# A change to a kernel

A Trainium2 kernel in raw Bass. Each change is traced through the code before it is run; then its result is given, and at the end why.

## The inputs

From the reference program:

~~~python
kernel_name = 'mk_seq_postln_d1_jaxref_r8_20e676'
_drawn_inputs = setup_inputs
def setup_inputs(seed: int=0):
    np.random.seed(seed)
    _w = jnp.asarray
    def _L0_attn_setup():
        import jax, jax.numpy as jnp
        import numpy as np
        N_HEAD = 32
        ROPE_BASE = 10000.0
        def _rope_cos_sin(T, n_elem, dtype):
            theta = 1.0 / ROPE_BASE ** (jnp.arange(0, n_elem, 2, dtype=dtype) / n_elem)
            seq_idx = jnp.arange(T, dtype=dtype)
            idx_theta = jnp.outer(seq_idx, theta)
            idx_theta2 = jnp.concatenate([idx_theta, idx_theta], axis=-1)
            return (jnp.cos(idx_theta2), jnp.sin(idx_theta2))
        def _apply_rope(x, cos, sin):
            d2 = x.shape[-1] // 2
            rot = jnp.concatenate([-x[..., d2:], x[..., :d2]], axis=-1)
            return x * cos + rot * sin
        key = jax.random.key(seed)
        k1, k2, k3, k4 = jax.random.split(key, 4)
        B, T, C = (1, 256, 512)
        s_in = 1.0 / np.sqrt(C)
        return {'x': jax.random.normal(k1, (B, T, C), jnp.float32), 'w_attn': jax.random.normal(k2, (3 * C, C), jnp.float32) * s_in, 'w_proj': jax.random.normal(k3, (C, C), jnp.float32) * s_in, 'adapter_wte': jax.random.normal(k4, (10, C), jnp.float32), 'gating': jnp.ones((1,), jnp.float32)}
    _L0_attn_in = _L0_attn_setup()
    def _L0_ffn_setup():
        import jax, jax.numpy as jnp
        import numpy as np
        TOP_K = 2
        SCALING = 32.0 / 64.0
        key = jax.random.key(seed)
        ks = jax.random.split(key, 6)
        Bsz, S, Din, Dout, R, E = (4, 256, 512, 512, 64, 16)
        x = jax.random.normal(ks[0], (Bsz, S, Din), dtype=jnp.float32)
        base_w = jax.random.normal(ks[1], (Dout, Din), dtype=jnp.float32) * 0.02
        base_b = jax.random.normal(ks[2], (Dout,), dtype=jnp.float32) * 0.02
        A = jax.random.normal(ks[3], (R, Din), dtype=jnp.float32) * (1.0 / np.sqrt(Din))
        B = jax.random.normal(ks[4], (E, Dout, R), dtype=jnp.float32) * 0.02
        router_w = jax.random.normal(ks[5], (E, Din), dtype=jnp.float32) * 0.02
        return {'x': x, 'base_w': base_w, 'base_b': base_b, 'A': A, 'B': B, 'router_w': router_w}
    _L0_ffn_in = _L0_ffn_setup()
    _d = {'L0_attn_x': _L0_attn_in['x'], 'L0_attn_w_attn': _L0_attn_in['w_attn'], 'L0_attn_w_proj': _L0_attn_in['w_proj'], 'L0_attn_adapter_wte': _L0_attn_in['adapter_wte'], 'L0_attn_gating': _L0_attn_in['gating'], 'L0_ffn_base_w': _L0_ffn_in['base_w'], 'L0_ffn_base_b': _L0_ffn_in['base_b'], 'L0_ffn_A': _L0_ffn_in['A'], 'L0_ffn_B': _L0_ffn_in['B'], 'L0_ffn_router_w': _L0_ffn_in['router_w']}
    _x0 = _d['L0_attn_x']
    _d['L0_attn_x'] = jax.random.normal(jax.random.fold_in(jax.random.key(seed), 1), (2, 1024, 512), dtype=_x0.dtype)
    del _x0
    return _d
def setup_inputs(seed=0):
    import zlib
    import numpy as np
    out = dict(_drawn_inputs(seed))
    spreads = {}
    factors = {'L0_ffn_base_b': 3.179}
    for name, (base, spread) in spreads.items():
        noise = np.random.default_rng([zlib.crc32(name.encode()), seed]).standard_normal(out[name].shape)
        drawn = base * np.exp(spread * noise) if base else spread * noise
        out[name] = jnp.asarray(drawn.astype(out[name].dtype))
    for name, factor in factors.items():
        out[name] = (out[name] * factor).astype(out[name].dtype)
    return out
~~~

## The kernel

This version passes the check below. Parts that the changes do not touch are left out, as marked.

~~~python
from contextlib import ExitStack
import concourse.bass as bass
from concourse import mybir
F32 = mybir.dt.float32
F32R = mybir.dt.float32r
I32 = mybir.dt.int32
ALU = mybir.AluOpType
ACT = mybir.ActivationFunctionType
AX = mybir.AxisListType
NB, T, C, H = 2, 1024, 512, 32
HD = C // H
J = 10
E, R = 16, 64
P = 128
CC = C // P
TT = 512
NTT = T // TT
BANK = 512
HG = 4
GB = H // HG
G = NB * GB
QT = T // P
PARTS = 2
TERMS = [(0, 0), (1, 0), (0, 1)]
KR = len(TERMS) * HD
KX = KR + 2
HALF = P // 2
NEG = -3.0e38
VW = 32
# ... lines 30 to 32 left out
HEAD = {"y_added": 2, "unit_full": 4, "unit_read": 8, "roped": 2, "part_low": 2,
        "value_read": 2, "adapter_shifted": 2, "x_high": 2, "x_low": 2, "pst0": 16, "pst1": 16}
# ... lines 35 to 45 left out
NMB = len(MAX_BANKS)
NMX = HG * NMB
LEAD = 8
ROWS_LAG = 2
NORM_LAG = 3
NORM = [(0, 4), (4, 4)]
STEPS = [(0, 0), (0, 3), (0, 1), (0, 2)] + [(1, kb) for kb in (0, 7, 1, 6, 2, 5, 3, 4)]
NS = len(STEPS)
LAST_STEP = [max(n for n in range(NS) if STEPS[n][0] == hf) for hf in range(2)]
SCORE_BANKS = HG * NS
SCORE_BUFS, MAX_BUFS, PT_BUFS = 3, 4, 6
DIAGONAL = [n for n in range(NS) if STEPS[n][1] // 4 == STEPS[n][0]]
def queries(st):
    hf, kb = STEPS[st]
# ... lines 60 to 62 left out
def max_of(w):
    pr, r = divmod(w, 2 * NMB)
# ... lines 65 to 82 left out
SLOTS = NMX + 3
def place_slots():
    first, norm_at, calc_at, rows_at, slot, tiles = [], [], None, None, 0, 0
    for c in range(SCORE_BANKS):
# ... lines 87 to 90 left out
        for _ in range(PAIRS_AT.count(c)):
# ... lines 92 to 96 left out
            slot, tiles = slot + 2, tiles + 2
    assert slot == SLOTS and tiles == NMX
    return first + [SLOTS], norm_at, calc_at, rows_at
FIRST, NORM_AT, CALC_AT, ROWS_AT = place_slots()
# ... lines 101 to 104 left out
    if slot in NORM_AT:
# ... lines 106 to 112 left out
def use_of(g, slot):
    return USE0[g] + sum(held(g, n) for n in range(slot))
def norm_use(g, i):
    if i == 0:
        return use_of(g, NORM_AT[1])
    return use_of(g + 1, NORM_AT[0]) if g + 1 < G else USE0[G]
NORM_USES = [norm_use(_g, i) for _g in range(G) for i in range(len(NORM))]
# ... lines 120 to 126 stand in the diff
Y_BANK, PROJ_BANK, X_BANK, ROUTER_BANK, FF_BANK = 3, 4, 5, 2, (7, 6)
CW = [("w_projT", 0), ("base_wT", 0), ("B_T", 0), ("B_T", CC)]
def runs(pick):
    out, r = [], 0
    while r < len(TERMS):
# ... lines 132 to 134 left out
        out.append((r, n, TERMS[r][pick]))
        r += n
    return out
LOADS = 2 * (len(runs(0)) + len(runs(1)))
SOFT_ORDER = [(0, 0), (1, 0), (0, 1), (2, 0), (1, 1), (3, 0), (2, 1), (3, 1)]
SOFT_STEPS = (1, 4)
# ... lines 141 to 146 stand in the diff
    with eng.Fori(0, NTC // 2 - 3) as i:
        for k in range(2):
# ... lines 149 to 151 left out
def build(nc, d):
    with ExitStack() as ctx:
        def sem(name):
            return ctx.enter_context(nc.semaphore(name))
        def psum(name, cols, dt=F32):
            return ctx.enter_context(nc.psum_tensor(name, [P, cols], dt))
        def sb(stack, name, shape, dt=F32):
            return stack.enter_context(nc.sbuf_tensor(name, shape, dt))
        q_parts = nc.dram_tensor("q_parts", (NB * H, PARTS, HD, T), F32, kind="Internal").ap()
        k_parts = nc.dram_tensor("k_parts", (NB * H, PARTS, HD, T), F32, kind="Internal").ap()
        ident = sb(ctx, "ident", [P, P])
        ones = sb(ctx, "ones", [4 * QT, P], F32R)
# ... lines 164 to 166 left out
        mneg = sb(ctx, "mneg", [P, 2, 2, 2 * QT], F32R)
# ... lines 168 to 170 left out
        with ExitStack() as a:
# ... lines 172 to 174 left out
            xh, xl = [None, None], [None, None]
# ... lines 176 to 183 stand in the diff
            gate = sb(a, "gate", [P, 1])
# ... lines 185 to 189 left out
            with ExitStack() as a0:
                at_raw = sb(a0, "at_raw", [P, CC, J])
                ath = sb(a0, "ath", [P, CC, 80], F32R)
                atl = sb(a0, "atl", [P, CC, 80], F32R)
# ... lines 194 to 208 left out
        qs, ks = [None] * 3, [None] * 3
# ... lines 210 to 212 left out
        vb = [sb(bc, f"vb{i}", [P, QT, HG, VW]) for i in range(3)]
        yts = sb(bc, "yts", [P, T])
        rden = sb(bc, "rden", [P, QT, HG])
        ynew = sb(bc, "ynew", [P, QT, HG, HD])
        yrow = [sb(bc, f"yrow{i}", [P, BANK]) for i in range(len(NORM))]
        def rows_of(buf, i, dt=F32R):
# ... lines 219 to 231 stand in the diff
            wbl = sb(c, "wbl", [P, 8, C], F32R)
            xth = [sb(c, f"xth{i}", [P, CC, P], F32R) for i in range(2)]
            xtl = [sb(c, f"xtl{i}", [P, CC, P], F32R) for i in range(2)]
            bias = sb(c, "bias", [P, C])
# ... lines 236 to 238 left out
        def half(i, dt=None):
            return bank[i // 2][:, 512 * (i % 2):512 * (i % 2) + 512]
# ... lines 241 to 252 left out
        def S(name):
            if name not in s:
                s[name] = sem(name)
            return s[name]
        def three(pe, out, lh, ll, rh, rl, first, last):
            pe.matmul(out, lh, rh, start=first, stop=False)
            pe.matmul(out, ll, rh, start=False, stop=False)
            return pe.matmul(out, lh, rl, start=False, stop=last)
        NU = 4
        NV = 12
        TILES = NB * NTT
# ... lines 264 to 267 left out
        wst = [v_flat[:, i * CC * C:(i + 1) * CC * C].rearrange("p (c n) -> p c n", c=CC) for i in range(4)]
        WEIGHTS = [(wph[:], wpl[:]), (wfh, wfl), (wbh0, wbl[:, 0:CC]), (wbh1, wbl[:, CC:])]
# ... lines 270 to 283 stand in the diff
            sp.nop().then_inc(S("pst1"), HEAD["pst1"])
            def load_w(i):
                cs_, n0 = W_PIECES[i]
                sp.dma_start(w_raw[:, cs_, n0:n0 + C], wT_d[:, cs_, n0:n0 + C]).then_inc(S(f"w{i}_ld"), 16)
# ... lines 288 to 301 left out
            def load_x(b, u, tau, hf):
                sp.wait_ge(S("x_high"), HEAD["x_high"] + 2 * tau + hf)
                sp.wait_ge(S("x_low"), HEAD["x_low"] + 2 * tau + hf)
                sp.dma_start(xs[:], xT_d[:, 2 * hf:2 * hf + 2, b * T + u * TT:b * T + (u + 1) * TT]).then_inc(S("x_ld"), 16)
            def store_unit(b, u, tau, j):
                n = 4 * tau + j
                dst = (q_parts if j < 2 else k_parts)[bass.ds(b * H + (j % 2) * 16, 16)]
                sp.wait_ge(S("part_low"), HEAD["part_low"] + n + 1)
                for r in range(PARTS):
                    for hf in range(2):
                        sp.dma_start(dst[:, r, 8 * hf:8 * hf + 8, u * TT:(u + 1) * TT],
                                     part[j % 2][:, r, hf, :].bitcast(F32)).then_inc(S(f"pst{j % 2}"), 16)
# ... lines 314 to 332 stand in the diff
                    tau = NTT * b + u
                    more = tau + 1 < TILES
# ... lines 335 to 350 stand in the diff
                name, k0 = CW[n]
                sp.dma_start(wst[n], d[name].rearrange("(c p) n -> p c n", p=P)[:, k0:k0 + CC]).then_inc(S(f"cw{n}_ld"), 16)
            def sp_group(g):
                if g + 2 < G:
                    load_group(g + 2)
                if g == SPLIT_GROUP - 1:
                    sp.wait_ge(S("v_built"), GB)
# ... lines 358 to 393 left out
        def _(gp):
# ... lines 395 to 399 left out
                gp.tensor_tensor(part[j % 2][:, 1], rope[j % 2][:], part[j % 2][:, 0], ALU.subtract).then_inc(S("part_low"), 1)
            def normalise(g, i):
                q0, nq = NORM[i]
                k = len(NORM) * g + i
                src = yrow[i][:, 0:nq * P].rearrange("p (q h e) -> p q h e", q=nq, h=HG)
# ... lines 405 to 412 left out
            def build_v(g):
                if g >= 3:
                    gp.wait_ge(S("pv_done"), NS * (g - 2))
                gp.wait_ge(S("v_set"), 6)
                gp.tensor_copy(vb[g % 3][:, :, :, 0:HD], v_all[:, g].rearrange("p q (h e) -> p q h e", e=HD)
# ... lines 418 to 431 stand in the diff
                gp.wait_ge(S("y_added"), HEAD["y_added"] + len(NORM) * GB)
                gp.tensor_copy(ytile[t].rearrange("p (g n) -> p g n", g=GB), y_all[:, 0:GB, t, :]).then_inc(S("y_tile"), 1)
            def split_proj(c_):
                gp.wait_ge(S("cw0_ld"), 16)
                gp.tensor_copy(wph[:, c_], wst[0][:, c_]).then_inc(S("wp_high"), 1)
                gp.wait_ge(S("wp_high"), c_ + 1)
                gp.tensor_tensor(wpl[:, c_], wst[0][:, c_], wph[:, c_], ALU.subtract).then_inc(S("wp_low"), 1)
# ... lines 439 to 481 left out
            drive_tiles(gp, gp_c)
        @block.scalar
        def _(act):
            act.nop().then_inc(S("value_read"), HEAD["value_read"])
            act.nop().then_inc(S("x_high"), HEAD["x_high"])
# ... lines 487 to 499 stand in the diff
                act.wait_ge(S("roped"), HEAD["roped"] + n + 1)
                act.wait_ge(S(f"pst{j % 2}"), HEAD[f"pst{j % 2}"] + 16 * 4 * (2 * tau + j // 2))
                act.copy(part[j % 2][:, 0], rope[j % 2][:]).then_inc(S("part_high"), 1)
            def evac(tau, w, out, src):
                act.wait_ge(S("value_full"), NV * tau + w + 1)
                act.copy(out, src).then_inc(S("value_read"), 1)
# ... lines 506 to 518 left out
            for b in range(NB):
                for u in range(NTT):
                    tau = NTT * b + u
                    def v_out(a_):
                        return v_all[:, bass.ds(b * GB, GB), u * 4 + a_, :]
                    def y_out(a_):
# ... lines 525 to 561 stand in the diff
                act.wait_ge(S("pv_done"), NS * g + LAST_STEP[i] + 1)
                if g > 0:
                    act.wait_ge(S("max_full"), norm_use(g - 1, i) + 1)
                act.copy(yts[:, i * BANK:(i + 1) * BANK], values_out).then_inc(S("y_copied"), 1)
            def copy_out(g, i):
                act.wait_ge(S("max_full"), norm_use(g, i) + 1)
# ... lines 568 to 570 left out
            def act_group(g):
                for c in range(SCORE_BANKS):
                    st, h = divmod(c, HG)
                    if c in norm_chunk(g):
                        back, i = NORM_OF[norm_chunk(g).index(c)]
                        if g + back >= 0:
                            copy_out(g + back, i)
                    n, k = g * SCORE_BANKS + c, NS * g + st
                    if c == copy_at(g)[0]:
                        evac_y(g, 0)
                    if c == COPY_AT[1] - SCORE_BANKS and g > 0:
                        evac_y(g - 1, 1)
                    if c == 2 * HG and g == 0:
                        for i in range(2):
                            act.wait_ge(S(f"pst{i}"), HEAD[f"pst{i}"] + 16 * 4 * TILES * 2)
                    if h == 0 and k >= PT_BUFS:
                        act.wait_ge(S("pv_done"), k - PT_BUFS + 1)
                    act.wait_ge(S("score_full"), n + 1)
                    act.activation(pt[k % PT_BUFS][:, h, 0:width(st)], half(n % SCORE_BUFS)[:, 0:width(st)],
                                   ACT.Exp, scale=float(HD) ** -0.5).then_inc(S("exp_done"), 1)
            def high_b(n):
                act.wait_ge(S(f"cw{n}_ld"), 16)
                act.wait_ge(S("score_full"), G * SCORE_BANKS)
# ... lines 594 to 598 left out
            def tile_y(t, m):
                if ahead(t - 1):
                    act.wait_ge(S("y_transposed"), t - 1)
                bb, qt = t >> 3, t & 7
# ... lines 603 to 644 left out
        def _(ve):
            ve.nop().then_inc(S("unit_read"), HEAD["unit_read"])
            ve.nop().then_inc(S("roped"), HEAD["roped"])
            ve.nop().then_inc(S("adapter_shifted"), HEAD["adapter_shifted"])
            ve.nop().then_inc(S("x_low"), HEAD["x_low"])
# ... lines 650 to 657 stand in the diff
                                 xh[m][:, 2 * hf:2 * hf + 2], ALU.subtract).then_inc(S("x_low"), 1)
            x_low(0, 0, 0)
            w_low(0)
            x_low(0, 0, 1)
            w_low(1)
# ... lines 663 to 726 left out
            def max_bank(g, w, use):
                pr, par, pieces = max_of(w)
                h = 2 * par + pr
                ve.wait_ge(S("max_full"), use + 1)
                src, m = max_out(use), g % 3
                col, last = 0, None
                for qt, k0, nk in pieces:
                    blk = src[:, col:col + nk * P]
                    if k0 + nk == qt + 1:
                        last = ve.tensor_tensor_reduce(blk, blk, cmask[:, BANK - nk * P:], 1.0, NEG, ALU.add, ALU.max,
                                                       mx[m][:, 0, h, qt:qt + 1])
                    else:
                        last = ve.tensor_reduce(mx[m][:, 1, h, qt:qt + 1], blk, AX.X, ALU.max)
                    col += nk * P
                last.then_inc(S("max_read"), 1)
            def max_rows(g, use):
                ve.wait_ge(S("max_read"), reads_before(use))
                ve.tensor_reduce(mall[:], mx[g % 3][:].rearrange("p s h q -> p (h q) s"), AX.X, ALU.max
                                 ).then_inc(S("max_joined"), 1)
                ve.wait_ge(S("max_joined"), g + 1)
                rows = mall[:].rearrange("p (a n) -> p a n", a=2)
                ve.tensor_scalar(mneg[:, :, 0], rows, -1.0, None, ALU.mult).then_inc(S("max_neg_high"), 1)
                ve.wait_ge(S("max_neg_high"), g + 1)
                ve.scalar_tensor_tensor(out=mneg[:, :, 1], in0=rows, scalar=-1.0, in1=mneg[:, :, 0],
                                        op0=ALU.mult, op1=ALU.subtract).then_inc(S("max_negated"), 1)
            def copy_rows(g, use):
                ve.wait_ge(S("max_full"), use + 1)
                ve.tensor_copy(mrow[g % 3][:], max_out(use)[0:2 * HG * QT, 0:P]
                               ).then_inc(S("max_read"), 1)
            ve.wait_ge(S("mask_ld"), 16)
            ve.wait_ge(S("max_cleared"), 4)
            for b in range(NB):
                for u in range(NTT):
                    tau = NTT * b + u
                    rotate(tau, u, 0)
# ... lines 762 to 783 stand in the diff
                k = len(NORM) * g + i
# ... lines 785 to 787 left out
                src = yrow[i][:, 0:nq * P].rearrange("p (q h e) -> p q h e", q=nq, h=HG)
# ... lines 789 to 976 left out
        def _(pe):
# ... lines 978 to 995 stand in the diff
                o = j * 256 + hf * P
                for c_ in range(CC):
# ... lines 998 to 1006 stand in the diff
                return last
# ... lines 1008 to 1020 stand in the diff
                pe.wait_ge(S("roped"), HEAD["roped"] + 4 * tau + 2)
# ... lines 1022 to 1029 stand in the diff
                                         akbd[:, hg, hf].rearrange("p h j -> p (h j)"), start=(hf == 0), stop=(hf == 1))
                last.then_inc(S("adapter_scores"), 1)
            def a_trans(tau, a_, w):
                out = v_use(tau, w)
                pe.wait_ge(S("adapter_step"), SOFT_TILE * tau + soft_before(a_, 1) + SOFT_STEPS[1])
                src = pa[a_][:].rearrange("p h j -> p (h j)")
                for i in range(4):
                    last = pe.transpose(out[0:80, i * P:(i + 1) * P], src[:, 80 * i:80 * i + 80], ident[:])
                last.then_inc(S("value_full"), 1)
            def a_out(tau, a_, w):
                out = v_use(tau, w)
                pe.wait_ge(S("value_read"), HEAD["value_read"] + NV * tau + w - 1)
                for i in range(4):
                    last = pe.matmul(out[:, i * P:(i + 1) * P], pat[a_ % 2][:, i], avbd[:, i], start=True, stop=True)
                last.then_inc(S("value_full"), 1)
            def free_bank(use):
                if use >= USE0[G - 1]:
                    pe.wait_ge(S("max_read"), reads_before(MAX_TOTAL))
                    pe.wait_ge(S("out_copied"), NORM_USES.index(use))
                elif use < NMX + 1:
                    if use >= 2:
                        pe.wait_ge(S("max_read"), use - 1)
                elif use <= NMX + MAX_BUFS:
                    pe.wait_ge(S("max_read"), NMX - 1 if (use % MAX_BUFS) != 3 else NMX + 1)
                elif use - MAX_BUFS in NORM_USES:
                    pe.wait_ge(S("out_copied"), NORM_USES.index(use - MAX_BUFS) + 1)
                else:
                    pe.wait_ge(S("max_read"), reads_before(use - MAX_BUFS) + 1)
                return max_out(use)
            def score(g, c):
                st, h = divmod(c, HG)
                (_, kb), (q0, q1) = STEPS[st], queries(st)
# ... lines 1062 to 1138 stand in the diff
                out = free_bank(norm_use(g, i))
                for q in range(nq):
                    last = pe.transpose(out[:, q * P:(q + 1) * P], yts[:, (q0 + q) * P:(q0 + q + 1) * P], ident[:])
                last.then_inc(S("max_full"), 1)
            def weighted(g, st):
# ... lines 1144 to 1150 left out
                if st in DIAGONAL:
                    pe.wait_ge(S("diag_masked"), 8 * g + DIAGONAL.index(st) + 1)
                else:
                    pe.wait_ge(S("exp_done"), g * SCORE_BANKS + HG * (st + 1))
                src = pt[(NS * g + st) % PT_BUFS]
                for h in range(HG):
                    last = pe.matmul(values_out[VW * h:VW * h + VW, q0 - hf * BANK:], vb[g % 3][:, kb, h, :],
# ... lines 1158 to 1165 stand in the diff
                            back, i = NORM_OF[NORM_AT.index(slot)]
                            trans_out(g + back, i)
                        elif slot == ROWS_AT:
# ... lines 1169 to 1175 stand in the diff
                    if g == G - 1:
                        first_tiles(c)
                    score(g, c)
                    if g > 0 and c + SCORE_BANKS in values_at(g - 1):
# ... lines 1180 to 1192 stand in the diff
                    pe.wait_ge(S("max_read"), reads_before(MAX_TOTAL))
                    pe.wait_ge(S("out_copied"), len(NORM) * (G - 1) - 1)
                if ahead(t):
                    pe.wait_ge(S("y_low"), t)
                for c_ in range(CC):
# ... lines 1198 to 1312 left out
    qk = w[:2 * C].reshape(2, 2, 16, 2, 8, C).transpose(0, 1, 3, 2, 4, 5).reshape(2 * C, C)
# ... lines 1314 to 1333 left out
~~~

## The check

Each version is built for the chip and then run in the instruction-level simulator with its race detector on. The run must end, and the outputs must be finite and agree with the reference within bounds. A version can fail by a data race, a semaphore race, a deadlock, NaN or inf, wrong values, a read of memory that it has not written, or a refusal by the build. The simulator fills memory that was never written with NaN and refuses most reads of bytes that still belong to an earlier tile.

## Change 1, to the kernel above

~~~diff
--- before.py
+++ after.py
@@ -120,7 +120,11 @@
 def reads_before(use):
     return use - sum(n < use for n in NORM_USES)
 NTC = NB * QT
-EARLY = (16, 26)
+EARLY = (14, 20)
+EARLY_AT = [[(1, 1), (1, 3), (2, 1), (2, 2), (3, 0), (3, 1), (3, 3)], [(1, 1), (1, 2), (1, 3)]]
+LATE_AT = [(2, 1), (2, 3), (3, 1), (3, 3)]
+LEAD_FIRST = 2
+LEAD_CHUNKS = [2, 4]
 Y_AT = [0, 7]
 PROJ_AT = [(6, 12, 19, 20), (25, 29, 33, 35)]
 SPLIT_GROUP = G - 4
@@ -141,6 +145,8 @@
 SOFT_TILE = 4 * sum(SOFT_STEPS)
 def soft_before(a_, part_):
     return sum(SOFT_STEPS[p_] for _, p_ in SOFT_ORDER[:SOFT_ORDER.index((a_, part_))])
+def first_slots(c):
+    return min(FIRST[c], max(0, 2 * ((c - LEAD_CHUNKS[-1] - 2) // 2)))
 def drive_tiles(eng, step):
     for j in range(4):
         step(j, j % 2)
@@ -176,8 +182,10 @@
             for i in range(2):
                 xh[i] = sb(a, f"xh{i}", [P, CC, TT], F32R)
                 xl[i] = sb(a, f"xl{i}", [P, CC, TT], F32R)
-            wh = sb(a, "wh", [P, CC, 3 * C], F32R)
-            wl = sb(a, "wl", [P, CC, 3 * C], F32R)
+            wqh = sb(a, "wqh", [P, CC, 2 * C], F32R)
+            wql = sb(a, "wql", [P, CC, 2 * C], F32R)
+            wvh = sb(a, "wvh", [P, CC, C], F32R)
+            wvl = sb(a, "wvl", [P, CC, C], F32R)
             xs = sb(a, "xs", [P, 2, TT])
             part = [sb(a, f"part{i}", [P, PARTS, 2, TT], F32R) for i in range(2)]
             pat = [sb(a, f"pat{i}", [80, 4, P]) for i in range(2)]
@@ -219,13 +227,13 @@
             dims = "p a t" if len(buf.shape) == 3 else "p a b c"
             flat = buf[:].rearrange(f"{dims} -> p ({dims[2:]})")
             return (flat if flat.dtype == dt else flat.bitcast(dt))[:, i * C:(i + 1) * C]
-        yth, ytl = ([rows_of(qs[1], 2 * n + i).rearrange("p (c n) -> p c n", c=CC) for i in range(2)] for n in range(2))
-        gth, gtl = (ks[1][:, i].rearrange("p (c n) -> p c n", c=8) for i in range(2))
+        yth, ytl = ([rows_of(qs[2], 2 * n + i).rearrange("p (c n) -> p c n", c=CC) for i in range(2)] for n in range(2))
+        gth, gtl = (ks[2][:, i].rearrange("p (c n) -> p c n", c=8) for i in range(2))
         ytile, xin = ([rows_of(buf, i, F32) for i in range(2)] for buf in (vb[1], vb[2]))
         ar_raw = cmask[:, 0:CC * (R + E)].rearrange("p (c n) -> p c n", c=CC)
         x1, xb = ([v_all[:].rearrange("p g q n -> p (g q n)")[:, (2 * n + i) * C:(2 * n + i + 1) * C] for i in range(2)] for n in range(2))
         wfh, wfl, wbh0, wbh1 = (buf[:].rearrange("p r t -> p (r t)").rearrange("p (c n) -> p c n", c=CC)
-                                for buf in (qs[2], ks[2], qs[0], ks[0]))
+                                for buf in (qs[1], ks[1], qs[0], ks[0]))
         with ExitStack() as b:
             pt = [sb(b, f"pt{i}", [P, HG, BANK]) for i in range(PT_BUFS)]
         with ExitStack() as c:
@@ -270,14 +278,18 @@
         w_raw = y_flat[:, 0:CC * 3 * C].rearrange("p (c n) -> p c n", c=CC)
         x_raw = y_flat[:, CC * 3 * C:CC * 3 * C + 2 * TT].rearrange("p (c n) -> p c n", c=2)
         W_PIECES = [(slice(0, 2), 0), (slice(2, 4), 0), (slice(0, 4), C), (slice(0, 4), 2 * C)]
-        def issue_group(eng, g):
-            for dst, src, pick in ((qs[g % 3], q_parts, 0), (ks[g % 3], k_parts, 1)):
+        W_PARTS = [tuple((wv if n0 == 2 * C else wq)[:, cs_, n0 % (2 * C):n0 % (2 * C) + C] for wq, wv in ((wqh, wvh), (wql, wvl)))
+                   for cs_, n0 in W_PIECES]
+        def slot_of(g):
+            return 2 * g % 3
+        def issue_group(eng, g, slot, done):
+            for dst, src, pick in ((qs[slot], q_parts, 0), (ks[slot], k_parts, 1)):
                 heads = src[g * HG:(g + 1) * HG].rearrange("(r a) s d t -> a s d r t", a=2)
                 for r, n, p0 in runs(pick):
                     for par in range(2):
                         r0 = HALF * par + HD * r
                         eng.dma_start(dst[r0:r0 + HD * n].bitcast(F32),
-                                      heads[par, p0:p0 + n].rearrange("s d r t -> (s d) r t")).then_inc(S(f"qk{g % 3}"), 16)
+                                      heads[par, p0:p0 + n].rearrange("s d r t -> (s d) r t")).then_inc(S(done), 16)
         @block.sync
         def _(sp):
             sp.nop().then_inc(S("pst0"), HEAD["pst0"])
@@ -314,19 +326,19 @@
             def load_group(g):
                 if g >= 3:
                     sp.wait_ge(S("score_full"), SCORE_BANKS * (g - 2))
-                issue_group(sp, g)
-            def load_ones():
+                issue_group(sp, g, slot_of(g), f"qk{g % 3}")
+            def load_ones(slots, done):
                 sp.wait_ge(S("ones_set"), 1)
-                for i in range(3):
+                for i in slots:
                     for par in range(2):
                         r0 = HALF * par
                         sp.dma_start(ks[i][r0 + KR:r0 + KX].rearrange("s r (q t) -> s (r q) t", t=P).bitcast(F32),
-                                     ones[:].bitcast(F32)).then_inc(S("ones_ld"), 16)
+                                     ones[:].bitcast(F32)).then_inc(S(done), 16)
             def store_max(g, use):
                 sp.wait_ge(S("max_read"), reads_before(use) + 1)
                 for par in range(2):
                     r0 = HALF * par
-                    sp.dma_start(qs[g % 3][r0 + KR:r0 + KX].rearrange("s r (q t) -> s (r q) t", t=P).bitcast(F32),
+                    sp.dma_start(qs[slot_of(g)][r0 + KR:r0 + KX].rearrange("s r (q t) -> s (r q) t", t=P).bitcast(F32),
                                  mrow[g % 3][4 * QT * par:4 * QT * (par + 1)].bitcast(F32)).then_inc(S(f"mrow{g % 3}"), 16)
             for b in range(NB):
                 for u in range(NTT):
@@ -335,16 +347,27 @@
                     if more:
                         load_x(*divmod(tau + 1, NTT), tau + 1, 0)
                     store_unit(b, u, tau, 0)
-                    if more:
+                    if tau + 2 < TILES:
                         load_x(*divmod(tau + 1, NTT), tau + 1, 1)
                     store_unit(b, u, tau, 1)
+                    if tau + 2 == TILES:
+                        load_x(*divmod(tau + 1, NTT), tau + 1, 1)
+                    if not more:
+                        sp.wait_ge(S("unit_full"), HEAD["unit_full"] + NU * TILES)
+                        load_group(1)
                     store_unit(b, u, tau, 2)
-                    if not more:
-                        sp.wait_ge(S("value_full"), NV * TILES)
-                        load_group(1)
-                        load_ones()
-                        store_max(0, NMX)
+                    if tau == TILES - 3:
+                        sp.wait_ge(S("pst0"), HEAD["pst0"] + 16 * 4 * NTT * 2)
+                        sp.wait_ge(S("unit_full"), HEAD["unit_full"] + NU * (tau + 1))
+                        issue_group(sp, 0, 1, "qk_early")
+                    if tau == TILES - 2:
+                        sp.wait_ge(S("unit_full"), HEAD["unit_full"] + NU * (tau + 1))
+                        load_group(0)
+                        load_ones([slot_of(0)], "ones0_ld")
                     store_unit(b, u, tau, 3)
+            store_max(0, NMX)
+            sp.wait_ge(S("value_full"), NV * TILES)
+            load_ones([slot_of(1), slot_of(2)], "ones_ld")
             for n in range(2):
                 sp.wait_ge(S(f"pst{n}"), HEAD[f"pst{n}"] + 16 * 4 * TILES * 2)
             def load_weight(n):
@@ -418,14 +441,13 @@
                                ).then_inc(S("v_built"), 1)
             for tau in range(TILES):
                 for j in range(NU):
-                    if tau == TILES - 1 and j == NU - 1:
-                        gp.wait_ge(S("value_full"), NV * TILES)
-                        gp.wait_ge(S("value_read"), HEAD["value_read"] + NV * (TILES - 1))
-                        for i in range(3):
-                            gp.memset(vb[i][:, :, :, HD:HD + 1], 1.0).then_inc(S("v_set"), 1)
-                            gp.memset(vb[i][:, :, :, HD + 1:VW], 0.0).then_inc(S("v_set"), 1)
-                        build_v(0)
                     remainder(tau, j)
+            gp.wait_ge(S("unit_full"), HEAD["unit_full"] + NU * TILES)
+            gp.wait_ge(S("value_read"), HEAD["value_read"] + NV * (TILES - 1))
+            for i in range(3):
+                gp.memset(vb[i][:, :, :, HD:HD + 1], 1.0).then_inc(S("v_set"), 1)
+                gp.memset(vb[i][:, :, :, HD + 1:VW], 0.0).then_inc(S("v_set"), 1)
+            build_v(0)
             gp.wait_ge(S("part_low"), HEAD["part_low"] + 4 * TILES)
             def tile_y(t):
                 gp.wait_ge(S("pv_done"), (G - 2) * NS)
@@ -487,13 +509,15 @@
             def w_high(i):
                 cs_, n0 = W_PIECES[i]
                 act.wait_ge(S(f"w{i}_ld"), 16)
-                act.copy(wh[:, cs_, n0:n0 + C], w_raw[:, cs_, n0:n0 + C]).then_inc(S("w_high"), 1)
+                act.copy(W_PARTS[i][0], w_raw[:, cs_, n0:n0 + C]).then_inc(S("w_high"), 1)
             def x_high(tau, m, hf):
                 if tau == 0:
                     act.wait_ge(S(("x_ld", "x_first")[hf]), 16)
                 else:
                     act.wait_ge(S("x_ld"), 16 * (2 * tau + hf))
                     act.wait_ge(S("unit_full"), HEAD["unit_full"] + NU * (tau - 1))
+                if tau == TILES - 1:
+                    act.wait_ge(S("max_full"), EARLY[0])
                 act.copy(xh[m][:, 2 * hf:2 * hf + 2], x_raw if tau == 0 and hf == 1 else xs[:]).then_inc(S("x_high"), 1)
             def first(tau, j):
                 n = 4 * tau + j
@@ -525,37 +549,42 @@
                         return y_all[:, bass.ds(b * GB, GB), u * 4 + a_, :]
                     def vb_(w):
                         return half(4 + w % 2)
+                    def to_groups(w, out):
+                        evac(tau, w, out, vb_(w).rearrange("p (g n) -> p g n", g=GB))
+                    def to_pat(w):
+                        evac(tau, w, pat[w % 2][:], vb_(w)[0:80].rearrange("p (g n) -> p g n", g=4))
+                    end = tau == TILES - 1
                     first(tau, 0)
-                    if tau + 1 < TILES:
+                    if tau + 2 < TILES:
                         x_high(tau + 1, 1 - u, 0)
-                    evac(tau, 0, v_out(0), vb_(0).rearrange("p (g n) -> p g n", g=GB))
-                    evac(tau, 1, v_out(1), vb_(1).rearrange("p (g n) -> p g n", g=GB))
+                    to_groups(0, v_out(0))
+                    to_groups(1, v_out(1))
                     first(tau, 1)
-                    evac(tau, 2, v_out(2), vb_(2).rearrange("p (g n) -> p g n", g=GB))
-                    evac(tau, 3, v_out(3), vb_(3).rearrange("p (g n) -> p g n", g=GB))
+                    if not end:
+                        to_groups(2, v_out(2))
+                        to_groups(3, v_out(3))
+                    if tau + 2 == TILES:
+                        x_high(tau + 1, 1 - u, 0)
                     for a_ in range(4):
                         exp_a(tau, a_)
-                    evac(tau, 4, pat[0][:], vb_(4)[0:80].rearrange("p (g n) -> p g n", g=4))
-                    evac(tau, 5, pat[1][:], vb_(5)[0:80].rearrange("p (g n) -> p g n", g=4))
-                    if tau + 1 < TILES:
+                    if end:
+                        first(tau, 2)
+                        to_groups(2, v_out(2))
+                        first(tau, 3)
+                        to_groups(3, v_out(3))
+                    to_pat(4)
+                    to_pat(5)
+                    if not end:
                         x_high(tau + 1, 1 - u, 1)
-                    evac(tau, 6, y_out(0), vb_(6).rearrange("p (g n) -> p g n", g=GB))
-                    evac(tau, 7, y_out(1), vb_(7).rearrange("p (g n) -> p g n", g=GB))
-                    evac(tau, 8, pat[0][:], vb_(8)[0:80].rearrange("p (g n) -> p g n", g=4))
-                    evac(tau, 9, pat[1][:], vb_(9)[0:80].rearrange("p (g n) -> p g n", g=4))
-                    first(tau, 2)
-                    if tau == TILES - 1:
-                        evac(tau, 10, y_out(2), vb_(10).rearrange("p (g n) -> p g n", g=GB))
-                        evac(tau, 11, y_out(3), vb_(11).rearrange("p (g n) -> p g n", g=GB))
+                    to_groups(6, y_out(0))
+                    to_groups(7, y_out(1))
+                    to_pat(8)
+                    to_pat(9)
+                    if not end:
+                        first(tau, 2)
                         first(tau, 3)
-                    else:
-                        first(tau, 3)
-                        evac(tau, 10, y_out(2), vb_(10).rearrange("p (g n) -> p g n", g=GB))
-                        evac(tau, 11, y_out(3), vb_(11).rearrange("p (g n) -> p g n", g=GB))
-                    if tau == TILES - 2:
-                        for n in range(2):
-                            act.wait_ge(S(f"pst{n}"), HEAD[f"pst{n}"] + 16 * 4 * NTT * 2)
-                        issue_group(act, 0)
+                    to_groups(10, y_out(2))
+                    to_groups(11, y_out(3))
             act.wait_ge(S("part_high"), 4 * TILES)
             act.wait_ge(S("value_full"), NV * TILES)
             def evac_y(g, i):
@@ -650,8 +679,7 @@
             def w_low(i):
                 cs_, n0 = W_PIECES[i]
                 ve.wait_ge(S("w_high"), i + 1)
-                ve.tensor_tensor(wl[:, cs_, n0:n0 + C], w_raw[:, cs_, n0:n0 + C], wh[:, cs_, n0:n0 + C],
-                                 ALU.subtract).then_inc(S("w_low"), 1)
+                ve.tensor_tensor(W_PARTS[i][1], w_raw[:, cs_, n0:n0 + C], W_PARTS[i][0], ALU.subtract).then_inc(S("w_low"), 1)
             def x_low(tau, m, hf):
                 ve.wait_ge(S("x_high"), HEAD["x_high"] + 2 * tau + hf + 1)
                 ve.tensor_tensor(xl[m][:, 2 * hf:2 * hf + 2], x_raw if tau == 0 and hf == 1 else xs[:],
@@ -762,22 +790,24 @@
                     rotate(tau, u, 1)
                     if tau == 0:
                         spread_adapter()
-                    if tau == TILES - 1:
+                    if tau + 2 == TILES:
                         for w in range(EARLY[0]):
                             max_bank(0, w, w)
                     if tau + 1 < TILES:
                         x_low(tau + 1, 1 - u, 0)
+                    else:
+                        for w in range(*EARLY):
+                            max_bank(0, w, w)
                     for a_, part_ in SOFT_ORDER:
                         (soft_shift, soft_scale)[part_](tau, a_)
                     if tau + 1 < TILES:
                         x_low(tau + 1, 1 - u, 1)
                     rotate(tau, u, 2)
-                    if tau + 1 == TILES:
-                        for w in range(EARLY[0], NMX):
-                            max_bank(0, w, w)
-                        max_rows(0, NMX)
-                        copy_rows(0, NMX)
                     rotate(tau, u, 3)
+            for w in range(EARLY[1], NMX):
+                max_bank(0, w, w)
+            max_rows(0, NMX)
+            copy_rows(0, NMX)
             ve.wait_ge(S("roped"), HEAD["roped"] + 4 * TILES)
             def invert(g, i):
                 q0, nq = NORM[i]
@@ -978,18 +1008,18 @@
             pe.nop().then_inc(S("unit_full"), HEAD["unit_full"])
             def adapter():
                 pe.wait_ge(S("adapter_low"), 1)
-                for i, (w0, bk) in enumerate(((1, 6), (2, 7))):
-                    pe.wait_ge(S("w_low"), w0 + 2)
+                for i, (piece, bk) in enumerate(((2, 6), (3, 7))):
+                    pe.wait_ge(S("w_low"), piece + 1)
+                    high, low = W_PARTS[piece]
                     for c_ in range(CC):
-                        last = three(pe, half(bk)[0:80], ath[:, c_], atl[:, c_], wh[:, c_, w0 * C:(w0 + 1) * C],
-                                     wl[:, c_, w0 * C:(w0 + 1) * C], c_ == 0, c_ == CC - 1)
+                        last = three(pe, half(bk)[0:80], ath[:, c_], atl[:, c_], high[:, c_], low[:, c_], c_ == 0, c_ == CC - 1)
                     last.then_inc(S(("adapter_k_full", "adapter_v_full")[i]), 1)
             def adapter_transposes():
                 pe.wait_ge(S("adapter_k_copied"), 1)
                 for i in range(4):
                     last = pe.transpose(half(6)[:, 80 * i:80 * i + 80], pat[0][:, i], ident[0:80, 0:80])
                 last.then_inc(S("adapter_k_transposed"), 1)
-            def unit_half(tau, m, j, hf, between=None):
+            def unit_half(tau, m, j, hf):
                 n = 4 * tau + j
                 if hf == 0:
                     pe.wait_ge(S("unit_read"), HEAD["unit_read"] + 4 * (n - 1))
@@ -998,9 +1028,7 @@
                     if n == 0 and hf == 0 and c_ % 2 == 0:
                         pe.wait_ge(S("x_low"), HEAD["x_low"] + c_ // 2 + 1)
                         pe.wait_ge(S("w_low"), c_ // 2 + 1)
-                    if c_ == 2 and between:
-                        between()
-                    last = three(pe, half(2 * (j % 2) + hf), wh[:, c_, o:o + P], wl[:, c_, o:o + P],
+                    last = three(pe, half(2 * (j % 2) + hf), wqh[:, c_, o:o + P], wql[:, c_, o:o + P],
                                  xh[m][:, c_], xl[m][:, c_], c_ == 0, c_ == CC - 1)
                 if hf == 1:
                     last.then_inc(S("unit_full"), 1)
@@ -1008,13 +1036,15 @@
             def v_use(tau, w):
                 pe.wait_ge(S("value_read"), HEAD["value_read"] + NV * tau + w - 1)
                 return half(4 + w % 2)
-            def values(tau, m, a_, between=None):
+            def values(tau, m, a_):
                 out = v_use(tau, a_)
                 for c_ in range(CC):
-                    if c_ == 2 and between:
-                        between()
+                    if tau + 2 >= TILES and (a_, c_) in EARLY_AT[tau + 2 - TILES]:
+                        early_max()
+                    if tau + 1 == TILES and (a_, c_) in LATE_AT:
+                        early_max()
                     last = three(pe, out, xh[m][:, c_, a_ * P:(a_ + 1) * P], xl[m][:, c_, a_ * P:(a_ + 1) * P],
-                                 wh[:, c_, 2 * C:3 * C], wl[:, c_, 2 * C:3 * C], c_ == 0, c_ == CC - 1)
+                                 wvh[:, c_], wvl[:, c_], c_ == 0, c_ == CC - 1)
                 last.then_inc(S("value_full"), 1)
             def a_scores(tau, a_):
                 m = 4 * tau + a_
@@ -1022,8 +1052,8 @@
                 pe.wait_ge(S("adapter_shifted"), HEAD["adapter_shifted"] + m - 1)
                 if m == 0:
                     pe.wait_ge(S("adapter_k_spread"), 4)
-                if tau == TILES - 1 and a_ < 2:
-                    pe.wait_ge(S("max_read"), EARLY[0])
+                if tau + 2 >= TILES and a_ < 2:
+                    pe.wait_ge(S("max_read"), EARLY[tau + 2 - TILES])
                 for hg in range(2):
                     for hf in range(2):
                         last = pe.matmul(half(6 + a_ % 2)[:, hg * 160:hg * 160 + 160], rope[hg][:, hf, a_ * P:(a_ + 1) * P],
@@ -1062,77 +1092,101 @@
                 if c == 0:
                     pe.wait_ge(S(f"mrow{g % 3}"), 32 * (g // 3 + 1))
                 if g == 0 and c == 0:
-                    pe.wait_ge(S("ones_ld"), 16 * 6)
+                    pe.wait_ge(S("ones0_ld"), 16 * 2)
+                if g == 1 and c == 0:
+                    pe.wait_ge(S("ones_ld"), 16 * 4)
                 n = g * SCORE_BANKS + c
                 if n >= SCORE_BUFS:
                     pe.wait_ge(S("exp_done"), n + 1 - SCORE_BUFS)
                 r0 = HALF * (h % 2)
-                pe.matmul(half(n % SCORE_BUFS)[:, 0:q1 - q0], ks[g % 3][r0:r0 + KX, h // 2, kb * P:(kb + 1) * P],
-                          qs[g % 3][r0:r0 + KX, h // 2, q0:q1], start=True, stop=True).then_inc(S("score_full"), 1)
-            def max_scores(g, w, use):
+                pe.matmul(half(n % SCORE_BUFS)[:, 0:q1 - q0], ks[slot_of(g)][r0:r0 + KX, h // 2, kb * P:(kb + 1) * P],
+                          qs[slot_of(g)][r0:r0 + KX, h // 2, q0:q1], start=True, stop=True).then_inc(S("score_full"), 1)
+            def max_scores(g, w, use, slot):
                 pr, par, pieces = max_of(w)
                 r0 = HALF * par
+                out, col = free_bank(use), 0
+                for qt, k0, nk in pieces:
+                    last = pe.matmul(out[:, col:col + nk * P], qs[slot][r0:r0 + KR, pr, qt * P:(qt + 1) * P],
+                                     ks[slot][r0:r0 + KR, pr, k0 * P:(k0 + nk) * P], start=True, stop=True)
+                    col += nk * P
+                last.then_inc(S("max_full"), 1)
+            def group_max(g, w, use):
                 if w == 0:
                     pe.wait_ge(S(f"qk{g % 3}"), 16 * LOADS * (g // 3 + 1))
-                out, col = free_bank(use), 0
-                for qt, k0, nk in pieces:
-                    last = pe.matmul(out[:, col:col + nk * P], qs[g % 3][r0:r0 + KR, pr, qt * P:(qt + 1) * P],
-                                     ks[g % 3][r0:r0 + KR, pr, k0 * P:(k0 + nk) * P], start=True, stop=True)
-                    col += nk * P
-                last.then_inc(S("max_full"), 1)
+                max_scores(g, w, use, slot_of(g))
+            def trans_rows(g, use):
+                pe.wait_ge(S("max_negated"), g + 1)
+                pe.transpose(free_bank(use)[0:2 * HG * QT, 0:P], mneg[:].rearrange("p a s n -> p (a s n)").bitcast(F32),
+                             ident[:]).then_inc(S("max_full"), 1)
             early = [0]
-            def early_max(last_of):
-                for _ in range(2):
-                    w = early[0]
-                    if w < last_of:
-                        if EARLY[0] <= w < EARLY[0] + 2:
-                            pe.wait_ge(S("adapter_shifted"), HEAD["adapter_shifted"] + 4 * TILES - 1 + w % 2)
-                        max_scores(0, w, w)
-                        early[0] = w + 1
+            def early_max():
+                w = early[0]
+                if w == 0:
+                    pe.wait_ge(S("qk_early"), 16 * LOADS)
+                if w == EARLY[0]:
+                    pe.wait_ge(S("qk0"), 16 * LOADS)
+                for n in range(2):
+                    if w in (0, *EARLY):
+                        before = 4 * (TILES - 2 + (0, *EARLY).index(w)) - 1 + n
+                        pe.wait_ge(S("adapter_shifted"), HEAD["adapter_shifted"] + before)
+                    max_scores(0, w + n, w + n, 1 if w < EARLY[0] else slot_of(0))
+                early[0] = w + 2
             for b in range(NB):
                 for u in range(NTT):
                     tau = NTT * b + u
-                    end = tau == TILES - 1
-                    def first_part():
-                        if end:
-                            early_max(EARLY[0])
-                    def second_part():
-                        if end:
-                            early_max(EARLY[1])
                     pe.wait_ge(S("x_low"), HEAD["x_low"] + (2 * (tau + 1) if tau else 1))
                     for j in range(2):
                         unit_half(tau, u, j, 0)
                         unit_half(tau, u, j, 1)
                     if tau == 0:
                         adapter()
-                    for a_ in range(4):
-                        values(tau, u, a_, first_part)
-                        first_part()
-                        if tau == 0 and a_ == 1:
-                            adapter_transposes()
-                    for a_ in range(3):
-                        a_scores(tau, a_)
-                    unit_half(tau, u, 2, 0)
-                    a_scores(tau, 3)
-                    unit_half(tau, u, 2, 1)
-                    a_trans(tau, 0, 4)
-                    a_trans(tau, 1, 5)
-                    unit_half(tau, u, 3, 0, second_part)
-                    a_out(tau, 0, 6)
-                    second_part()
-                    a_out(tau, 1, 7)
-                    a_trans(tau, 2, 8)
-                    a_trans(tau, 3, 9)
-                    second_part()
-                    unit_half(tau, u, 3, 1, second_part)
-                    a_out(tau, 2, 10)
-                    second_part()
-                    a_out(tau, 3, 11)
-            pe.wait_ge(S("value_full"), NV * TILES)
-            def trans_rows(g, use):
-                pe.wait_ge(S("max_negated"), g + 1)
-                pe.transpose(free_bank(use)[0:2 * HG * QT, 0:P], mneg[:].rearrange("p a s n -> p (a s n)").bitcast(F32),
-                             ident[:]).then_inc(S("max_full"), 1)
+                    if tau < TILES - 1:
+                        for a_ in range(4):
+                            values(tau, u, a_)
+                            if tau == 0 and a_ == 1:
+                                adapter_transposes()
+                        for a_ in range(3):
+                            a_scores(tau, a_)
+                        unit_half(tau, u, 2, 0)
+                        a_scores(tau, 3)
+                        unit_half(tau, u, 2, 1)
+                        a_trans(tau, 0, 4)
+                        a_trans(tau, 1, 5)
+                        unit_half(tau, u, 3, 0)
+                        a_out(tau, 0, 6)
+                        a_out(tau, 1, 7)
+                        a_trans(tau, 2, 8)
+                        a_trans(tau, 3, 9)
+                        unit_half(tau, u, 3, 1)
+                        a_out(tau, 2, 10)
+                        a_out(tau, 3, 11)
+                    else:
+                        values(tau, u, 0)
+                        values(tau, u, 1)
+                        a_scores(tau, 0)
+                        a_scores(tau, 1)
+                        unit_half(tau, u, 2, 0)
+                        a_scores(tau, 2)
+                        a_scores(tau, 3)
+                        unit_half(tau, u, 2, 1)
+                        unit_half(tau, u, 3, 0)
+                        unit_half(tau, u, 3, 1)
+                        values(tau, u, 2)
+                        values(tau, u, 3)
+                        a_trans(tau, 0, 4)
+                        a_trans(tau, 1, 5)
+                        early_max()
+                        a_out(tau, 0, 6)
+                        a_out(tau, 1, 7)
+                        early_max()
+                        a_trans(tau, 2, 8)
+                        a_trans(tau, 3, 9)
+                        early_max()
+                        a_out(tau, 2, 10)
+                        a_out(tau, 3, 11)
+            while early[0] < NMX:
+                early_max()
+            trans_rows(0, NMX)
             def trans_out(g, i):
                 q0, nq = NORM[i]
                 pe.wait_ge(S("y_copied"), 2 * g + 1 + i)
@@ -1158,8 +1212,13 @@
                                      src[:, h, 0:q1 - q0], start=(kb == 0), stop=(st == LAST_STEP[hf]))
                 last.then_inc(S("pv_done"), 1)
             def pe_group(g):
+                slots = FIRST if g else [first_slots(c) for c in range(SCORE_BANKS)] + [SLOTS]
                 for c in range(SCORE_BANKS):
-                    for slot in range(FIRST[c], FIRST[c + 1]):
+                    if g == 0 and c in LEAD_CHUNKS:
+                        for w in range(2):
+                            w += 2 * (LEAD_FIRST + LEAD_CHUNKS.index(c))
+                            group_max(1, w, NMX + 1 + w)
+                    for slot in range(slots[c], slots[c + 1]):
                         if not held(g, slot) or g == G - 1:
                             continue
                         if slot in NORM_AT:
@@ -1169,7 +1228,7 @@
                             trans_rows(g + 1, use_of(g, slot))
                         else:
                             n, w = max_tile(slot)
-                            max_scores(g + n, w, use_of(g, slot))
+                            group_max(g + n, w, use_of(g, slot))
                     if g == G - 1 and c in norm_chunk(g):
                         back, i = NORM_OF[norm_chunk(g).index(c)]
                         trans_out(g + back, i)
@@ -1180,13 +1239,10 @@
                         weighted(g - 1, values_at(g - 1).index(c + SCORE_BANKS))
                     if c in values_at(g):
                         weighted(g, values_at(g).index(c))
-            for w in range(EARLY[1], NMX):
-                max_scores(0, w, w)
-            trans_rows(0, NMX)
             pe.wait_ge(S("unit_read"), HEAD["unit_read"] + 4 * NU * TILES)
             pe.wait_ge(S("value_read"), HEAD["value_read"] + NV * TILES)
-            for w in range(LEAD):
-                max_scores(1, w, NMX + 1 + w)
+            for w in range(2 * LEAD_FIRST):
+                group_max(1, w, NMX + 1 + w)
             def t_y(t, m):
                 pe.wait_ge(S("y_tile"), t + 1)
                 if isinstance(t, int) and t == 0:
~~~

### Trace

1. Hunks in order.
 - Constants: EARLY becomes (14, 20), with EARLY_AT, LATE_AT, LEAD_FIRST and LEAD_CHUNKS added.
 - `first_slots` is added, a later schedule for group 0.
 - `wh`/`wl` are split into `wqh`, `wql` (16 KiB each) and `wvh`, `wvl` (8 KiB each).
 - `yth`, `ytl`, `gth`, `gtl` move to slot 2, and `wfh`, `wfl` to slot 1.
 - W_PARTS and `slot_of(g) = 2*g % 3` are added, and `issue_group` takes a slot and a semaphore.
 - sync: early load of group 0 into slot 1 (`qk_early`), then slot 0 (`qk0`), and group 1 into slot 2. Ones are split into `ones0_ld` and `ones_ld`, and `store_max` moves later.
 - gpsimd: `vb` memsets follow all remainders.
 - scalar: new order in the last tile, and `x_high(3)` waits on `max_full`.
 - vector: max banks 0–13 in tile 2, 14–19 in tile 3, the rest after.
 - tensor: early maxima inside `values`, a reordered last tile, and leads 4–7 inside group 0.

2. Weight pieces. Piece 2 has n0=512, so it is `wqh[:, :, 512:1024]`. Piece 3 has n0=1024, and 1024 % 1024 = 0, so it is all of `wvh`. The adapter waits `piece + 1` = 3 and 4. `unit_half` reads o = j*256+hf*128, at most 896, plus 128, inside 1024. `values` uses `wvh[:, c_]`, 512 columns. Every column has a writer before its first read, through `w_low`.

3. Is group 0 in DRAM when the early load starts at tau=1? Its q and k heads 0–3 come from units j=0 and j=2, both on `pst0`. The wait is 16+16*4*2*2 = 272, the head plus four stores of 64. All four are already issued and no fifth is in flight, so partial DMA counts cannot satisfy it.

4. What lies under slot 1? Lines 210–212 are left out. `xh`/`xl` are 8 KiB each, and so are `qs`/`ks`. The order suggests slot 0 over xh0/xl0, slot 1 over xh1/xl1 and slot 2 over `wqh`. The early load waits `unit_full` = 4+8. Units 2 and 3 of tile 1 follow its values on the tensor queue, and the Trainium skill's TensorE page says matmuls complete in program order. So xh[1] has no reader left. The next writer, `x_high(3)`, waits `max_full` 14. `x_low(3)` waits for that `x_high`, which covers xl[1].

5. Early counts. EARLY_AT[0] has 7 entries, so w=0..13. EARLY_AT[1] has 3, so 14..19. LATE_AT has 4, so 20..27, and three more calls reach 33. The while loop ends at NMX, a multiple of 4, hence even. At w=0 the waits on `adapter_shifted` are 2+7 and 2+8 (m=6, m=7). At w=14 they are 2+11 and 2+12, and at w=20 2+15 and 2+16. The first two a_scores of tiles 2 and 3 wait `max_read` 14 and 20. Banks 6 and 7 are handed over in both directions.

6. Can tile 2 lock?
 - sync: `load_x(3,0)` wants x_high 2+6, all of tile 2's. After two stores, `load_x(3,1)` wants x_high and x_low 2+7.
 - scalar runs `x_high(3,0)` after values 2 and 3 and waits `max_full` 14. The tensor engine issues w=12,13 in `values(2,3)` at c_=3, needing `max_read` up to 12.
 - vector reads 0–13 before `x_low(3,0)`.
 - scalar's `x_high(3,1)` comes after pat 4 and 5, and its load is already issued.
 The chain moves. The later sync wait, `unit_full` 16, follows store 2, and unit 11 needs no store 3.

7. Slot 0 is loaded then. `unit_full` 16 means all tile-2 reads of xh[0] are over. Tile 3 uses xh[1]. `ones0_ld` gets 2×16 and the score waits 32. Slots 1 and 2 get 4×16 on `ones_ld`, waited as 64 before group 1. The slot 1 ones come after `value_full` 48, past the last xh[1] read.

8. Can tile 3 lock? Tensor order is units 0,1, values 0,1, scores 0,1, half unit 2, scores 2,3, rest of unit 2, unit 3, values 2,3. Unit 15 wants `unit_read` 8+56, so units through 13. At (2,3) w=22 wants `max_read` 21, that is `max_bank(20)`, which vector reaches after `rotate(3,3)`. That needs unit 15, issued before, plus the softmax, which needs scalar's four `exp_a`. These now precede `first(3,2)` and `to_groups(2)`. `values(3,2)` wants `value_read` 2+36+1, which `to_groups(0)` gives. `a_trans(0,4)` wants three reads, and scalar reaches the third after `first(3,2)`. Stores 0 and 1 are issued before sync waits `unit_full` 20, so `first(3,2)` and `first(3,3)` find their `pst` counts. No cycle.

9. Early reuse of weight space. Group 1 goes to slot 2 after `unit_full` 20; only `wvh`/`wvl` are still read. `vb` is 12 KiB and `yts` 4 KiB, which would fill `wql`'s 16 KiB. The memsets wait `unit_full` 20. The split matches this, on the inferred order. `v_all[:, 0]` is batch 0, covered by `value_read` 2+36.

10. Slot rotation. 2g%3 gives 0,2,1,0. Group 2's load is behind `value_full` 48, and group 3 waits `score_full` 48, the end of group 0 in slot 0. Groups 13, 14, 15 have slots 2, 1, 0 where they had 1, 2, 0. The tail aliases are swapped to match, so row tiles still land where group 13 was.

11. Leads. Uses NMX+1..NMX+4 come before the groups, w=4,5 at chunk 2 and w=6,7 at chunk 4. `first_slots` is 0 through c=7 and 2 at c=8, so slots start at chunk 7 and the use order stays monotone. `trans_rows(0, NMX)` waits `max_negated`, so every early bank has been read. Index 48 is SLOTS, so no slot is lost.

12. Does the delay trap scalar? `copy_out(0,0)` runs before the exp of its norm chunk and waits `max_full`. The tensor engine can run at most three chunks ahead of exp. `first_slots` rises one slot per chunk from 6, and FIRST averages (NMX+3)/48 per chunk. The min leaves FIRST where group 0 has caught up. Whether this holds at the norm chunk depends on PAIRS_AT and `place_slots`, which are left out. The same holds for vector's group loop if it masks diagonals. This cannot be settled from the printed lines.

13. Weighing. No printed line gives a fault. The riskiest new access is the slot 1 load over xh[1] between tiles 1 and 3, closed by `unit_full` 12 on one side and `act.wait_ge(S("max_full"), EARLY[0])` on the other. The residual risk is a deadlock from the delayed group 0 slots, then an overlap in the unseen layout. The forecast is a pass.

Verdict before the run: it passes the check (chance of passing: 69 in 100).

### Result

The version failed with a data race.

~~~text
RaceCondition: Single-core race (core 0)
WRITE(pt1) without proper synchronization with prior op READ(part0) that updates pst0 to 480, but this WRITE only waited on pst0 >= 464. The prior op is SDMA packets on HWDGE queue of SP (qSPDynamicHW) engines 0,1,2,3,4,5,6,7,8,9,10,11,12,13,14,15 (#102 on engine 0).
Prior Instruction I-188 :  SP DMACopy wait:S[part_low]>=17 out=[dt.float32@k_parts_set+1049088:[[32768, 16], [1024, 8], [1, 512]]] in=[dt.float32@part0_set:[[2048, 128], [1, 1], [1, 512]]] queue=qSPDynamicHW mode=Copy oob_is_err=True cce_op=AluOpType.bypass single_packet=False ant_dge_precooked=False  update:S[pst0]+=16
Current Instruction I-1296 : ACT Activation wait:S[score_full]>=8 out=[dt.float32@pt1_set+1536:[[2048, 128], [1, 128]]] in=[dt.float32@bank0_set+512:[[1024, 128], [1, 128]], 0, 0.25, 0] func=ActivationFunctionType.Exp  update:S[exp_done]++1
~~~

## Trying a fix

The message sets a store's read of `part0` against the exp write of `pt1`. `part_low>=17` is 2+14+1: unit 14, tile 3, `store_unit(..., 2)`. Its first DMA brings `pst0` from 464 to 480; all four end at 528. Scalar's last `pst0` wait, in `first(3, 2)`, is 16+64*7 = 464. `score_full>=8` is chunk 7, step 1, h=3, but `act_group` awaits 528 only at chunk 8. Formerly `load_group(1)` followed store 2, so the leads' `qk1` wait ordered the store's reads before every score. The change issues `load_group(1)` before store 2, and `mrow0` evidently does not cover all its engines. Scalar must await both full `pst` counts before `pt1`. Moving the existing wait to chunk 4 does so and keeps the early load; the same wait covers `part1`.

~~~diff
--- before.py
+++ after.py
@@ -610,5 +610,5 @@
                     if c == COPY_AT[1] - SCORE_BANKS and g > 0:
                         evac_y(g - 1, 1)
-                    if c == 2 * HG and g == 0:
+                    if c == HG and g == 0:
                         for i in range(2):
                             act.wait_ge(S(f"pst{i}"), HEAD[f"pst{i}"] + 16 * 4 * TILES * 2)
~~~

The scalar engine now holds 528 on both counts before any write of `pt1`, so all stores from both parts are finished. Sync issues stores 2 and 3 before `store_max`, which already precedes score 0, so the wait adds no cycle. Chunks 0 to 6 drew no report, and likely `pt0` lies wholly below `part0`. What remains is the delayed group 0 slots, or another ordering lost with the moved load. A pass is more likely than not. Chance of passing: 74 in 100.

The patched version passed the check.

The pass confirms that the missing order was scalar's full wait on the stores before it writes `pt1`; the patched version was not run on a chip. Moving that wait to chunk 4 cures the fault and keeps the early load of group 1. It gives up only exps of chunks 4 to 7 running beside the last stores. That `pt0` lies below `part0` is the forecast's guess at left-out allocation lines. The run bears out what the fix needs of it: chunks 0 to 3 still write `pt0` before that wait, and the check reported no race. The forecast's "Scalar must await both full `pst` counts before `pt1`" claims more than the message shows, which names only a read of `part0` and only `pst0`; no run tried the wait on `pst0` alone at chunk 4.

## Why change 1 failed

The rule is on the Trainium skill's DMA page: within one queue of one engine a later packet's write comes after an earlier packet's read, and nothing is ordered across engines.

In the passing kernel, the load of group 1 was issued behind the store, and the tensor engine waited `qk1` before any score, so that load likely covered the store's reads on every engine. The `mrow0` transfer is still issued later, but by that page's rule for the number of engines its destination of 2 partitions likely puts it on two of them only.

A chip has the same gap and could store exp values into `k_parts`.

The trace in hindsight. Step 9 looked only at `unit_full` 20 for group 1's earlier load, and step 8 checked the `pst` counts only for `first(3,2)` and `first(3,3)`. Neither asked what the old order of store and load had protected. No step visited `pt` over `part`, or the printed wait `if c == 2 * HG and g == 0:`. Step 13's "No printed line gives a fault" was false, and so was its forecast of a pass.

The printed code gave the warning: `pt` is allocated after stack `a` closes, so its bytes may be those of `part`, and chunks 4 to 7 write `pt[1]` before that wait. The exact overlap depends on allocation lines that are left out, but the question could be raised without them.

The count of 272 in step 3 and the waits in step 5 hold on recount. The deadlock that step 12 feared did not occur: the patched version ran to its end.

To carry over. When a DMA issue moves ahead of another on the same queue, list every wait on its semaphore that also implied the other's reads were over. Then check that each reuse of that source buffer is still ordered after the reads, by a wait for the store's full count or for that of a later transfer on the same queue that covers every engine the store used.
